# A change to a kernel

A Trainium2 kernel in raw Bass. Each change is traced through the code before it is run; then its result is given, and at the end why.

## The inputs

The reference program's inputs, by name, type and shape:

~~~text
L0_attn_hidden_states: float32 [16, 256, 128]
L0_attn_Wq: float32 [128, 128]
L0_attn_bq: float32 [128]
L0_attn_Wk: float32 [128, 128]
L0_attn_bk: float32 [128]
L0_attn_Wv: float32 [128, 128]
L0_attn_bv: float32 [128]
L0_attn_W1: float32 [128, 128]
L0_attn_b1: float32 [128]
L0_attn_W2: float32 [128, 16]
L0_attn_b2: float32 [16]
L0_ffn_router_w: float32 [32, 128]
L0_ffn_router_bias: float32 [32]
L0_ffn_gate_w: float32 [32, 128, 128]
L0_ffn_up_w: float32 [32, 128, 128]
L0_ffn_down_w: float32 [32, 128, 128]
L0_ffn_sgate_w: float32 [512, 128]
L0_ffn_sup_w: float32 [512, 128]
L0_ffn_sdown_w: float32 [128, 512]
L1_attn_ln1_g: float32 [128]
L1_attn_ln1_b: float32 [128]
L1_attn_ln2_g: float32 [128]
L1_attn_ln2_b: float32 [128]
L1_attn_time_decay: float32 [128]
L1_attn_time_first: float32 [128]
L1_attn_time_mix_k: float32 [128]
L1_attn_time_mix_v: float32 [128]
L1_attn_time_mix_r: float32 [128]
L1_attn_att_Wk: float32 [128, 128]
L1_attn_att_Wv: float32 [128, 128]
L1_attn_att_Wr: float32 [128, 128]
L1_attn_att_Wo: float32 [128, 128]
L1_attn_cm_k: float32 [128]
L1_attn_cm_r: float32 [128]
L1_attn_ffn_Wk: float32 [512, 128]
L1_attn_ffn_Wr: float32 [128, 128]
L1_attn_ffn_Wv: float32 [128, 512]
L1_ffn_shared_w1: float32 [512, 128]
L1_ffn_shared_w2: float32 [128, 512]
L1_ffn_experts_w1: float32 [8, 512, 128]
L1_ffn_experts_w2: float32 [8, 128, 512]
L1_ffn_gate_w: float32 [8, 128]
~~~

## The kernel

This version passes the check below. Parts that the changes do not touch are left out, as marked.

~~~python
import itertools
from contextlib import ExitStack
import numpy as np
import concourse.bass as bass
from concourse import mybir
F32 = mybir.dt.float32
F32R = mybir.dt.float32r
BF16 = mybir.dt.bfloat16
I32 = mybir.dt.int32
ALU = mybir.AluOpType
ACT = mybir.ActivationFunctionType
AX = mybir.AxisListType
P = 128
NB, T = 16, 256
TILES = NB * T // P
GROUPS = 8
TPG = TILES // GROUPS
GW = TPG * P
BPG = GW // T
TPB = T // P
N = TILES * P
# ... lines 22 to 33 left out
LN_EPS = 1e-5
# ... lines 35 to 37 left out
FROM = 1
# ... lines 39 to 56 left out
def together(*streams):
    streams = list(streams)
    while streams:
        for x in list(streams):
            if next(x, streams) is streams:
                streams.remove(x)
class Chain:
    def __init__(self, eng, sem, base=0):
        self.eng, self.sem, self.base, self.n = eng, sem, base, 0
    def mark(self, ins):
        self.n += 1
        ins.then_inc(self.sem, 1)
    def wait(self):
        self.eng.wait_ge(self.sem, FROM + self.base + self.n)
    def link(self, ins):
        self.mark(ins)
        self.wait()
def build(nc, a, out):
    top = ExitStack()
    with top:
# ... lines 77 to 80 left out
        def ready_semaphores(n):
            engines = (nc.sync, nc.scalar, nc.vector, nc.gpsimd, nc.tensor)
            for i in range(n):
                ready.append(nc.alloc_semaphore(f"ready_{next(serial)}"))
                engines[i % len(engines)].sem_inc(ready[-1], FROM)
# ... lines 86 to 89 left out
        def plain_semaphore(name):
            taken.append(nc.alloc_semaphore(f"{name}_{next(serial)}"))
# ... lines 92 to 98 left out
        serial = itertools.count()
        ready_semaphores(100)
        x_tok = keep("x_tok", N)
# ... lines 102 to 105 left out
        stats = keep("stats", TILES * 6)
        mean = keep("mean", TILES)
        rstd = keep("rstd", TILES)
        spread = keep("spread", TILES)
        root_tmp = keep("root_tmp", 2 * TILES)
# ... lines 111 to 114 left out
        def row_stats(dve, src, done):
            with dve.Fori(0, GROUPS) as g:
                for t in range(TPG):
                    nc.vector.bn_stats(at(stats, g * (TPG * 6) + t * 6, 6),
                                       at(src, g * GW + t * P)).then_inc(done, 1)
            dve.wait_ge(done, FROM + TILES)
        def merge_stats(c, st, mean_, var_, tmp_, count):
            s = st.rearrange("p (t s) -> p t s", s=6)
            c.mark(nc.vector.tensor_tensor(mean_, s[:, :, 1], s[:, :, 4], ALU.add))
            c.link(nc.vector.tensor_tensor(tmp_, s[:, :, 1], s[:, :, 4], ALU.subtract))
            c.mark(nc.vector.tensor_scalar(mean_, mean_, 0.5, None, ALU.mult))
            c.link(nc.vector.tensor_tensor(tmp_, tmp_, tmp_, ALU.mult))
# ... lines 127 to 132 stand in the diff
            for _ in range(ROOT_STEPS):
                c.wait()
                c.mark(nc.vector.tensor_tensor(tmp, y, y, ALU.mult))
                yield
                c.wait()
                c.mark(nc.vector.scalar_tensor_tensor(tmp, tmp, -0.5, v, ALU.mult, ALU.mult))
                yield
                c.wait()
                c.mark(nc.vector.scalar_tensor_tensor(y, tmp, 1.5, y, ALU.add, ALU.mult))
                yield
            c.wait()
        def inverse_root(c, y, v, tmp):
            for _ in inverse_root_steps(c, y, v, tmp):
                pass
        def merged_root(c, st, mean_, rstd_, tmp_):
            merge_stats(c, st, mean_, rstd_, tmp_, P // 2)
            c.link(nc.vector.tensor_scalar(tmp_, rstd_, 1.0 / P, LN_EPS, ALU.mult, ALU.add))
            inverse_root(c, rstd_, tmp_, root_tmp[:, 0:rstd_.shape[1]])
        def group_root_steps(c, st, mv, rstd_, var_, tmp):
            for t in range(TPG):
                c.mark(nc.vector.bn_aggr(mv[:, 2 * t:2 * t + 2], st[:, t * 6:t * 6 + 6]))
            yield
            c.wait()
            c.mark(nc.vector.tensor_scalar(var_[:, :], mv[:, :].rearrange("p (t s) -> p t s", s=2)[:, :, 1], LN_EPS, None,
                                           ALU.add))
            yield
            c.wait()
            yield from inverse_root_steps(c, rstd_[:, :], var_[:, :], tmp)
        def group_stats(c, src, st):
            for t in range(TPG):
                c.mark(nc.vector.bn_stats(st[:, t * 6:t * 6 + 6], src[:, t * P:(t + 1) * P]))
        def group_root(c, src, st, mv, rstd_, var_):
            group_stats(c, src, st)
            c.wait()
            for _ in group_root_steps(c, st, mv, rstd_, var_, root_tmp[:, 0:TPG]):
                pass
        def norm_dve(dve, c, src, stats_done):
            row_stats(dve, src, stats_done)
            merged_root(c, stats[:, :], mean[:, :], rstd[:, :], spread[:, :])
        def norm_rows(dve, src, dst, done, tiles=TPG):
            with dve.Fori(0, GROUPS) as g:
                for t in range(TPG):
                    last = nc.vector.tensor_scalar(
                        at(dst, g * GW + t * P), at(src, g * GW + t * P),
                        at(mean, g * TPG + t, 1), at(rstd, g * TPG + t, 1), ALU.subtract, ALU.mult)
# ... lines 178 to 198 left out
        with ExitStack() as s:
            loaded, made = semaphore("x_loaded"), semaphore("constants_made")
            with nc.Block() as block:
                @block.sync
                def _(sp):
# ... lines 204 to 207 left out
                def _(dve):
                    nc.vector.memset(ones[:, :], 1.0)
                @block.gpsimd
                def _(pool):
# ... lines 212 to 224 left out
def attention0(nc, a, env):
    x_tok, y_tok, h_tok = env["x_tok"], env["y_tok"], env["h_tok"]
    ident, ones = env["ident"], env["ones"]
    phase = ExitStack()
    with phase:
# ... lines 230 to 238 left out
        with ExitStack() as s:
# ... lines 240 to 249 left out
            h_fm = tb("h_fm", N)
# ... lines 251 to 259 left out
            rows_ready, fm_ps, fm_sb = sem("rows_ready"), sem("fm_ps"), sem("fm_sb")
            v_ps, v_sb = sem("v_ps"), sem("v_sb")
            qk_ps, qk_sb, turned_ps, turned_sb = map(sem, ("qk_ps", "qk_sb", "turned_ps", "turned_sb"))
# ... lines 263 to 272 left out
            with nc.Block() as block:
                @block.sync
                def _(sp):
# ... lines 276 to 288 left out
                def _(pool):
# ... lines 290 to 295 left out
                def _(pe):
                    env["transposes"](pe, h_tok, ps[6:8], rows_ready, fm_ps, fm_sb)
                    pe.wait_ge(weights, FROM + WLOADS * 16)
                    pe.wait_ge(fm_sb, FROM + GROUPS)
# ... lines 300 to 347 left out
                def _(act):
                    with act.Fori(0, GROUPS // 2) as g2:
                        for u in range(2):
                            act.wait_ge(fm_ps, FROM + g2 * 2 + u + 1)
                            nc.scalar.activation(at(h_fm, g2 * (2 * GW) + u * GW, GW), ps[6 + u][:, :],
                                                 ACT.Copy).then_inc(fm_sb, 1)
                    for n in range(2 * NTURN):
# ... lines 355 to 357 left out
                        nc.scalar.activation(
                            dst[:, hq * TPG:(hq + 1) * TPG, half * NB // 2:(half + 1) * NB // 2, :],
                            ps[2 + n % 2][:, :].rearrange("p (h b t) -> p h b t", h=TPG, t=HI),
                            ACT.Copy).then_inc(turned_sb, 1)
# ... lines 362 to 369 left out
                def _(dve):
# ... lines 371 to 385 left out
                    def centre(g):
# ... lines 387 to 393 left out
                        c.wait()
# ... lines 395 to 403 left out
                        c.wait()
                        dve.sem_inc(centred, 1)
# ... lines 406 to 426 left out
        with ExitStack() as s:
# ... lines 428 to 459 left out
            stats = env["stats"]
            HALF = HEADS // 2
            HV = PARTS * VC
            with nc.Block() as block:
                @block.vector
                def _(dve):
# ... lines 466 to 473 left out
                    with dve.Fori(0, NB) as b_:
# ... lines 475 to 480 left out
                        dve.sem_inc(qk_rows, 1)
# ... lines 482 to 539 left out
                def _(act):
                    with act.Fori(0, NB) as b_:
# ... lines 542 to 549 left out
                        nc.scalar.activation(at(k_sum, b_ * HEADS, HEADS), pso[1][:, 0:HEADS],
                                             ACT.Copy).then_inc(ksum_sb, 1)
                    with act.Fori(0, NB // 2) as b2_:
                        for u in range(2):
                            act.wait_ge(q_ps_act, FROM + b2_ * QS + u * (QS // 2) + 1)
                            nc.scalar.activation(k_neg[u][:, :], at(k_tok, b2_ * (2 * TPB * HEADS) + u * TPB * HEADS,
                                                                    TPB * HEADS),
                                                 ACT.Copy, scale=-1.0).then_inc(neg_ready, 1)
                            for j in range(TPB):
# ... lines 559 to 570 left out
                                nc.scalar.activation(part[:, :, 0, :], cols[:, :].rearrange(
                                    "p (h r) -> p h r", r=VC), ACT.Copy).then_inc(hi_ready, 1)
# ... lines 573 to 578 left out
                                nc.scalar.activation(part[:, :, 1, :], rest[:, :].rearrange(
                                    "p (h r) -> p h r", r=VC), ACT.Copy).then_inc(mid_ready, 1)
                                signs(1).then_inc(masks_act, 1)
                @block.gpsimd
                def _(pool):
# ... lines 584 to 602 left out
                    with pool.Fori(0, NB // 2) as b2_:
                        for u in range(2):
                            for j in range(TPB):
# ... lines 606 to 619 left out
                                nc.gpsimd.tensor_tensor(r3, c3, part[:, :, 0, :], ALU.subtract).then_inc(rest_ready, 1)
# ... lines 621 to 624 left out
                def _(pe):
# ... lines 626 to 701 left out
def routed(nc, a, env, layer):
    x_tok, y_tok, h_tok, ident = (env[n] for n in ("x_tok", "y_tok", "h_tok", "ident"))
    stats, mean, rstd, spread = (env[n] for n in ("stats", "mean", "rstd", "spread"))
    gated = layer == 0
    E, K, SH, WE = ((E0, K0, SH0, WE0), (E1, K1, CH1, WE1))[layer]
    pre = f"e{layer}_"
    LW = E + 8
    NP, PT, GPP = 2, TILES // 2, GROUPS // 2
    PE_COLS = PT * E
    JT = -(-(K * PT + E - 1) // TPG) * TPG
    JQ = JT // TPG
    QUADS = NP * JQ
# ... lines 714 to 720 stand in the diff
    if gated:
        assert ROWS == ROWS0
        ys.append(env["ys0"])
    OVER = NP - 1 if gated else NP
    with ExitStack() as s:
        def tb(name, cols, dt=F32, rows=P):
            return s.enter_context(nc.sbuf_tensor(pre + name, [rows, cols], dt))
        def bank(name, n=1):
            return s.enter_context(nc.psum_tensor(pre + "ps_" + name, [P, n * GW], F32))
        sem = lambda n: env["semaphore"](pre + n)
        plain = lambda n: env["plain_semaphore"](pre + n)
        SPLIT = (("sgate0", SH * P), ("sup0", SH * P)) if gated else (("sw1", SH * P),)
        w_hi = {n: tb(n + "_hi", c, F32R) for n, c in SPLIT}
        w_lo = {n: tb(n + "_lo", c, F32R) for n, c in SPLIT}
        w_down = tb("w_down", SH * P)
# ... lines 736 to 739 left out
        logits, left = tb("logits", PT * LW), tb("left", PT * LW)
        best, chosen, total = tb("best", PT * 8), tb("chosen", PT * 8), tb("total", PT)
# ... lines 742 to 744 left out
        count, padded, ends, base = (tb(n, E) for n in ("count", "padded", "ends", "base"))
# ... lines 746 to 756 left out
        OWN = 4 if gated else GROUPS
        h_hi, h_lo = ([tb(f"{n}{i}", GW, F32R) for i in range(OWN)] for n in ("h_hi", "h_lo"))
        h_fm = [tb(f"h_fm{i}", GW) for i in range(OWN)]
        with ExitStack() as lent:
            def early(name, dt=F32):
                return [lent.enter_context(nc.sbuf_tensor(f"{pre}{name}{g}", [P, GW], dt)) for g in range(OWN, GROUPS)]
            h_hi, h_lo, h_fm = h_hi + early("h_hi", F32R), h_lo + early("h_lo", F32R), h_fm + early("h_fm")
# ... lines 764 to 774 left out
        if gated:
# ... lines 776 to 778 left out
            ps_t, ps_l, ps_count, ps_sum = ps_x[0], ps_x[1], ps_h, [ps_y]
        else:
            ps_up, ps_hh, ps_yy = ([bank(f"{n}{i}") for i in range(2)] for n in ("up", "h", "y"))
            ps_x, ps_l = [bank("x")], bank("l")
            ps_t, ps_count, ps_sum = ps_x[0], ps_hh[0], ps_yy
# ... lines 784 to 789 stand in the diff
            sem, ("shifted", "exped", "mask_ready", "counted", "summed", "ranked", "placed", "owner_ready", "owner_ps"))
        dve_own, gate_ps, up_ps, silu_ready, hidden_ready, sum_ps, sum_out = map(
            sem, ("dve_own", "gate_ps", "up_ps", "silu_ready", "hidden_ready", "sum_ps", "sum_out"))
# ... lines 793 to 796 left out
        x_ps, x_sb, first_ps, t_silu, t_hidden, h_ps, h_sb, y_ps, y_sb = map(
# ... lines 798 to 802 left out
        def tile(x, t):
            return x[:, t * P:(t + 1) * P]
        def group(x, g):
            return x[:, g * GW:(g + 1) * GW]
        with nc.Block() as block:
            @block.sync
            def _(sp):
# ... lines 810 to 827 left out
                for n in range(QUADS + LAG):
                    if n < QUADS:
                        part, q = divmod(n, JQ)
                        if q == 0:
                            for g in range(part * GPP, (part + 1) * GPP):
# ... lines 833 to 843 left out
                if not gated:
                    for g in range(GROUPS):
                        sp.wait_ge(x_ready, FROM + g + 1)
                        sp.dma_start(env["out"][g * BPG:(g + 1) * BPG].rearrange("b (u p) c -> p b u c", p=P),
                                     group(x_tok, g).rearrange("p (b u c) -> p b u c", u=TPB, c=P)).then_inc(
# ... lines 849 to 855 left out
            def _(pool):
# ... lines 857 to 862 left out
                nc.gpsimd.memset(flow3[:, :, 1:PT], 1.0).then_inc(constants, 1)
# ... lines 864 to 868 left out
                for i, (n, c) in enumerate(SPLIT):
# ... lines 870 to 872 left out
                    nc.gpsimd.tensor_tensor(w_lo[n][:, :], w_stage[i][:, :], w_hi[n][:, :].bitcast(F32),
                                            ALU.subtract).then_inc(lo_made, 1)
                pool.wait_ge(cleared, FROM + 16 * NP)
                for part in range(NP):
                    pool.wait_ge(placed, FROM + part + 1)
                    for t in range(part * PT, (part + 1) * PT):
# ... lines 879 to 884 left out
                for part in range(OVER):
# ... lines 886 to 888 left out
                    for t in range(part * PT, (part + 1) * PT):
# ... lines 890 to 897 left out
                        if t % TPG == TPG - 1 and g % GPP:
                            env["residual_add"](pool, g - 1, normed, x_ready)
                    env["residual_add"](pool, (part + 1) * GPP - 1, normed, x_ready)
            @block.tensor
            def _(pe):
                def turn(g):
                    pe.wait_ge(h_ready, FROM + g + 1)
                    pe.wait_ge(fm_sb, FROM + g)
                    for t in range(TPG):
                        last = nc.tensor.transpose(ps_t[:, t * P:(t + 1) * P], tile(h_tok, g * TPG + t), ident[:, :])
                    last.then_inc(fm_ps, 1)
                def route(g):
                    if g == 0:
                        pe.wait_ge(small, FROM + (32 if gated else 16))
                    pe.wait_ge(fm_sb, FROM + g + 1)
# ... lines 913 to 919 stand in the diff
                    last.then_inc(logit_ps, 1)
                def totals(part):
                    if part == 0:
                        pe.wait_ge(constants, FROM + 7)
                    pe.wait_ge(mask_ready, FROM + part + 1)
                    nc.tensor.matmul(ps_count[:, 0:PE_COLS], ones_bf[:, :], M.rearrange("p t e -> p e t"),
                                     start=True, stop=True).then_inc(counted, 1)
                def ranks(part):
                    pe.wait_ge(summed, FROM + part + 1)
                    nc.tensor.matmul(ps_count[:, 0:PE_COLS], later[:, :], mask[:, :], start=True, stop=True).then_inc(ranked, 1)
                def owners(part):
                    pe.wait_ge(owner_ready, FROM + part + 1)
                    nc.tensor.matmul(ps_l[0:1, 0:P], owner[:, :], ident[:, :], start=True, stop=True).then_inc(owner_ps, 1)
                def products(dst, name, o, g):
                    wh, wl = w_hi[name][:, o:o + P], w_lo[name][:, o:o + P]
                    nc.tensor.matmul(dst, wl, h_hi[g][:, :], start=True, stop=False)
                    nc.tensor.matmul(dst, wh, h_lo[g][:, :], start=False, stop=False)
                    return nc.tensor.matmul(dst, wh, h_hi[g][:, :], start=False, stop=True)
                def shared_first(n):
                    g, i = divmod(n, SH)
# ... lines 940 to 949 left out
                def shared_second(n):
                    g, i = divmod(n, SH)
# ... lines 952 to 956 left out
                    for t in range(TPG):
                        last = nc.tensor.matmul(ps_sum[g % len(ps_sum)][:, t * P:(t + 1) * P],
                                                hidden[n % 2][:, t * P:(t + 1) * P], w_down[:, i * P:(i + 1) * P],
                                                start=(i == 0 and t == 0), stop=(i == SH - 1), skip_group_check=True)
                    last.then_inc(sum_ps, 1)
                def unit(n):
                    shared_first(n)
                    if n:
                        shared_second(n - 1)
                for g in range(GPP + 1):
                    if g < GPP:
# ... lines 968 to 985 stand in the diff
                        ranks(1)
                    if n == AT_OWNERS:
                        owners(1)
                shared_second(SU - 1)
                pe.wait_ge(sum_out, FROM + GROUPS)
                cols = [[pe.alloc_register(f"{pre}col{i}_{t}") for t in range(TPG)] for i in range(2)]
# ... lines 992 to 1073 left out
            def combine_slot(n):
                part, i = divmod(n, JQ if gated else JT)
                i -= 4 if gated else 10
                return (part - 1) * PT + i if part and 0 <= i < PT else None
# ... lines 1078 to 1081 left out
            def _(act):
                def norm_y(g):
                    if g == 0:
                        act.wait_ge(y_scaled, FROM + 1)
                    for t in range(g * TPG, (g + 1) * TPG):
                        last = nc.scalar.activation(tile(y_tok, t), tile(y_tok, t), ACT.Identity,
# ... lines 1088 to 1103 stand in the diff
                    nc.scalar.activation(dst, dst, ACT.Exp).then_inc(exped, 1)
                def shared(n):
                    if gated:
                        act.wait_ge(gate_ps, FROM + n + 1)
                        act.wait_ge(hidden_ready, FROM + max(n - 1, 0))
                        nc.scalar.activation(silu[n % 2][:, :], ps_gu[n % 2][:, 0:GW], ACT.Silu).then_inc(silu_ready, 1)
                    else:
# ... lines 1111 to 1135 stand in the diff
                    act.wait_ge(x_ps, FROM + q + 1)
                    act.wait_ge(first_ps, FROM + max(q - 1, 0) * (1 if gated else TPG))
                    nc.scalar.activation(x_turned[q % 2][:, :], ps_x[q % len(ps_x)][:, :], ACT.Copy).then_inc(x_sb, 1)
                def silu_out(n):
# ... lines 1140 to 1148 left out
                def h_out(n):
                    act.wait_ge(h_ps, FROM + n + 1)
                    act.wait_ge(y_ps, FROM + max(n - 1, 0))
                    nc.scalar.activation(h_turned[n % 2][:, :], (ps_h if gated else ps_hh[n % 2])[:, :],
                                         ACT.Copy).then_inc(h_sb, 1)
# ... lines 1154 to 1160 left out
                    if gated and n + 1 < QUADS:
                        x_out(n + 1)
                    if not gated and n % TPG == 1 and n // TPG + 1 < QUADS:
                        x_out(n // TPG + 1)
# ... lines 1165 to 1184 stand in the diff
                    dve.wait_ge(logit_ps, FROM + (part + 1) * GPP)
                    src = ps_l[:, 0:PE_COLS].rearrange("p (t e) -> p t e", e=E)
                    if gated:
                        ins = nc.vector.tensor_tensor(L[:, :, 0:E], src, bias[:, :].unsqueeze(1).broadcast_to([P, PT, E]),
# ... lines 1189 to 1193 left out
                def choose(part):
                    t0, t1 = part * PT, (part + 1) * PT
                    g = G[:, t0:t1]
                    logits_in(part)
                    yield
                    for t in range(PT):
                        c.mark(nc.vector.max(B[:, t], L[:, t, 0:E]))
                        if t % 8 == 7:
                            yield
                    c.wait()
                    first = B[:, :, 0:1].broadcast_to([P, PT, E])
                    nc.vector.tensor_tensor(g, L[:, :, 0:E], first, ALU.subtract).then_inc(shifted, 1)
                    c.link(nc.vector.tensor_copy(C[:, :, 0:K], B[:, :, 0:K]))
                    for t in range(PT):
                        c.mark(nc.vector.match_replace(R[:, t], C[:, t], L[:, t], -OUTSIDE))
                        if t % 4 == 3:
                            yield
                    c.wait()
                    c.link(nc.vector.tensor_tensor(M, L[:, :, 0:E], R[:, :, 0:E], ALU.not_equal))
                    dve.sem_inc(mask_ready, 1)
                def shares(part):
                    g = G[:, part * PT:(part + 1) * PT]
# ... lines 1216 to 1220 left out
                    c.link(nc.vector.tensor_tensor(g, g, total[:, :].unsqueeze(2).broadcast_to([P, PT, E]), ALU.mult))
                def bases(part):
                    dve.wait_ge(counted, FROM + part + 1)
                    here = ps_count[:, 0:PE_COLS]
                    tot = here.rearrange("p (e t) -> p e t", t=PT)
                    c.link(nc.vector.tensor_reduce(count[:, :], tot, axis=AX.X, op=ALU.add))
                    c.link(nc.vector.tensor_scalar(padded[:, :], count[:, :], P / 2 - 0.5, BIG, ALU.add, ALU.add))
                    c.link(nc.vector.tensor_scalar(padded[:, :], padded[:, :], BIG, None, ALU.subtract))
                    c.link(nc.vector.tensor_tensor_scan(ends[:, :], one_row[:, :], padded[:, :], 0.0, ALU.mult, ALU.add))
                    c.link(nc.vector.tensor_tensor(base[:, :], ends[:, :], padded[:, :], ALU.subtract))
                    c.link(nc.vector.tensor_tensor(tot[:, :, 0], tot[:, :, 0], base[:, :], ALU.add))
                    c.link(nc.vector.tensor_tensor_scan(upto[:, :], flow[:, :], here, 0.0, ALU.mult, ALU.add))
                    dve.sem_inc(summed, 1)
                def place(part):
                    t0, t1 = part * PT, (part + 1) * PT
                    rank = ps_count[:, 0:PE_COLS].rearrange("p (t e) -> p t e", e=E)
                    c.mark(nc.vector.tensor_scalar(below[:, :], ends[:, :], tile_start[:, :], 0.0, ALU.subtract, ALU.is_le))
                    dve.wait_ge(ranked, FROM + part + 1)
                    c.link(nc.vector.tensor_tensor(PL[:, t0:t1], upto[:, :].rearrange("p (e t) -> p t e", t=PT), rank, ALU.add))
                    c.link(nc.vector.scalar_tensor_tensor(PL[:, t0:t1], PL[:, t0:t1], 1.0, M, ALU.add, ALU.mult))
                    for t in range(t0, t1):
                        c.mark(nc.vector.max(P8[:, t], PL[:, t]))
                    c.wait()
                    c.link(nc.vector.tensor_scalar(rows_of[:, t0 * K:t1 * K].rearrange("p (t k) -> p t k", k=K),
                                                   P8[:, t0:t1, 0:K], -1.0, None, ALU.add))
                    dve.sem_inc(placed, 1)
                    c.link(nc.vector.tensor_reduce(owner[:, :], below[:, :], axis=AX.X, op=ALU.add))
                    c.link(nc.vector.tensor_scalar(owner[:, :], owner[:, :], float(E - 1), float(WE), ALU.min, ALU.mult))
                    dve.sem_inc(owner_ready, 1)
# ... lines 1250 to 1255 stand in the diff
                    pick3 = pick[:, :].rearrange("p (t e) -> p t e", e=E)
                    for k in range(K):
                        c.link(nc.vector.tensor_tensor(pick3, PL[:, t0:t1], P8[:, t0:t1, k:k + 1].broadcast_to([P, PT, E]),
                                                       ALU.is_equal))
                        c.link(nc.vector.tensor_tensor(pick3, pick3, g, ALU.mult))
                        c.link(nc.vector.tensor_reduce(weight[:, k * TILES + t0:k * TILES + t1], pick3, axis=AX.X, op=ALU.add))
                        yield
                def shared(n):
                    dve.wait_ge(silu_ready, FROM + n + 1)
                    dve.wait_ge(up_ps, FROM + n + 1)
                    dve.wait_ge(sum_ps, FROM + max(n - 1, 0))
                    nc.vector.tensor_tensor(hidden[n % 2][:, :], ps_gu[n % 2][:, GW:2 * GW], silu[n % 2][:, :],
                                            ALU.mult).then_inc(hidden_ready, 1)
                def shared_out(g):
                    dve.wait_ge(sum_ps, FROM + (g + 1) * SH)
                    nc.vector.tensor_copy(group(y_tok, g), ps_sum[g % len(ps_sum)][:, :]).then_inc(sum_out, 1)
                c.mark(nc.vector.memset(L[:, :, E:LW], OUTSIDE))
                c.mark(nc.vector.memset(chosen[:, :], OUTSIDE))
# ... lines 1274 to 1297 stand in the diff
                        shared(n)
                        if n % SH == 0 and n:
                            shared_out(n // SH - 1)
                        if n < 16:
                            next(second, None)
                        if n == AT_TOTALS - 1:
                            for _ in second:
# ... lines 1305 to 1309 left out
                        if n == AT_OWNERS + 1:
                            table(1)
                            shares(1)
# ... lines 1313 to 1320 stand in the diff
                        if g == 5:
                            bases(1)
                        if g == 6:
# ... lines 1324 to 1329 left out
                cc = Chain(dve, own)
                def combine(t):
# ... lines 1332 to 1341 left out
                    first = g % GPP == 0
# ... lines 1343 to 1347 left out
                def x_stats(g):
                    dve.wait_ge(x_ready, FROM + g + 1)
                    for t in range(g * TPG, (g + 1) * TPG):
                        nc.vector.bn_stats(stats[:, t * 6:t * 6 + 6], tile(x_tok, t)).then_inc(x_stats_done, 1)
                def finish_part(part):
                    if gated:
                        x_stats((part + 1) * GPP - 1)
# ... lines 1355 to 1384 left out
                if gated:
                    dve.wait_ge(x_stats_done, FROM + PT)
                else:
                    finish_part(NP - 1)
def rwkv(nc, a, env):
    x_tok, y_tok, h_tok, ident = env["x_tok"], env["y_tok"], env["h_tok"], env["ident"]
    stats, mean, spread, root_tmp = (env[n] for n in ("stats", "mean", "spread", "root_tmp"))
# ... lines 1392 to 1395 left out
    with ExitStack() as s:
        def tb(name, cols, dt=F32, rows=P):
            return s.enter_context(nc.sbuf_tensor("c_" + name, [rows, cols], dt))
        def pair(name, cols):
# ... lines 1400 to 1404 left out
        sem = lambda n: env["semaphore"]("c_" + n)
# ... lines 1406 to 1411 left out
        rstd, scale1 = roots[:, 0:TILES], roots[:, TILES:2 * TILES]
# ... lines 1413 to 1425 left out
        ps_t = [bank(f"t{i}") for i in range(2)]
# ... lines 1427 to 1429 left out
        GPP, PT, GB = GROUPS // 2, TILES // 2, 2 * TPG
# ... lines 1431 to 1436 left out
        combined, tail_own, t_scaled, t_normed = map(sem, ("combined", "tail_own", "t_scaled", "t_normed"))
        shared2, rests_made, weights_made = map(sem, ("shared2", "rests_made", "weights_made"))
        FEEDS = ("cm_k", "cm_r")
        loaded, derived, chain0, scaled1 = map(sem, ("loaded", "derived", "chain0", "scaled1"))
# ... lines 1441 to 1448 left out
        peak_own, out_own, norm_own = map(sem, ("peak_own", "out_own", "norm_own"))
# ... lines 1450 to 1452 left out
        def tile(x, g, t):
            return x[:, (g * TPG + t) * P:(g * TPG + t + 1) * P]
        def col(x, g, t):
            return x[:, g * TPG + t:g * TPG + t + 1]
        with nc.Block() as block:
            @block.sync
            def _(sp):
# ... lines 1460 to 1463 left out
            def _(dve):
# ... lines 1465 to 1472 left out
                def row_scales(t0, t1):
# ... lines 1474 to 1487 left out
                    dve.sem_inc(scaled1, 1)
# ... lines 1489 to 1492 left out
                c0.wait()
                dve.sem_inc(rests_made, 1)
# ... lines 1495 to 1498 left out
                c0.wait()
                dve.sem_inc(weights_made, 1)
# ... lines 1501 to 1514 left out
                def peaks(g):
# ... lines 1516 to 1523 left out
                    cp.wait()
                    dve.wait_ge(widened, FROM + g)
                    nc.vector.scalar_tensor_tensor(b3(gaps[:, :]), k3, vec["time_first"][:, :], was, ALU.add,
                                                   ALU.subtract).then_inc(gaps_made, 1)
                def output_sums(g):
# ... lines 1529 to 1537 left out
                    co.wait()
# ... lines 1539 to 1542 left out
                    co.wait()
# ... lines 1544 to 1550 left out
                    co.wait()
# ... lines 1552 to 1555 left out
                    co.wait()
                    co.mark(nc.vector.tensor_tensor(num[:, :], num[:, :], put, ALU.add))
                    yield
                def output_ratio(g):
                    co.mark(nc.vector.reciprocal(den[:, :], den[:, :]))
                    co.wait()
# ... lines 1562 to 1564 left out
                def attended(g):
# ... lines 1566 to 1572 left out
                    cn.wait()
# ... lines 1574 to 1582 left out
                def rows_out(g):
# ... lines 1584 to 1588 left out
                    for t in range(TPG):
                        o = (g * TPG + t) * 6
                        nc.vector.bn_stats(stats[:, o:o + 6], tile(y_tok, g, t)).then_inc(stats_done, 1)
                        yield
                ct = Chain(dve, tail_own)
                def gathered_in(j):
                    g = GPP + j
                    for t in range(g * TPG, (g + 1) * TPG):
                        dve.wait_ge(gathered[t % GB], 16 * K0 * ((t - PT) // GB + 1))
# ... lines 1598 to 1606 left out
                    ct.wait()
                    dve.sem_inc(combined, TPG)
                    env["group_stats"](ct, group(y_tok, g), t_stats)
                def tail_root(j):
                    ct.wait()
# ... lines 1612 to 1614 left out
                def tail_added(j):
# ... lines 1616 to 1619 left out
                    ct.wait()
# ... lines 1621 to 1624 left out
                    ct.wait()
# ... lines 1626 to 1648 left out
            def _(act):
                nc.scalar.activation(decay[:, :], vec["time_decay"][:, :], ACT.Exp).then_inc(derived, 1)
                def rows_in(g):
                    act.wait_ge(scaled1, FROM + (1 if g < GPP else (g - GPP) // 2 + 2))
# ... lines 1653 to 1692 left out
                def exps(g):
                    act.wait_ge(gaps_made, FROM + g + 1)
                    e = ex[g % 2]
                    nc.scalar.activation(e[:, 0:GW], gaps[:, :], ACT.Relu, bias=turn_back[:, :])
                    nc.scalar.activation(e[:, GW:2 * GW], gaps[:, :], ACT.Relu, scale=-1.0)
                    nc.scalar.activation(e[:, 2 * GW:3 * GW], gaps[:, :], ACT.Relu, bias=turn_at[:, :], scale=-1.0)
                    nc.scalar.activation(e[:, 3 * GW:4 * GW], gaps[:, :], ACT.Relu).then_inc(widened, 1)
                    act.wait_ge(widened, FROM + g + 1)
                    nc.scalar.activation(e[:, :], e[:, :], ACT.Exp, scale=-1.0).then_inc(exped, 1)
# ... lines 1702 to 1740 left out
            def _(pool):
                for t in range(PT, TILES):
                    if t - PT >= GB:
                        pool.wait_ge(combined, FROM + ((t - PT - GB) // TPG + 1) * TPG)
# ... lines 1745 to 1750 left out
            def _(pe):
                def turn(src, g, ready, bank_, read, done):
                    pe.wait_ge(ready, FROM + g + 1)
                    pe.wait_ge(read, FROM + g)
                    for t in range(TPG):
                        last = nc.tensor.transpose(bank_[:, t * P:(t + 1) * P], tile(src, g, t), ident[:, :])
                    last.then_inc(done, 1)
# ... lines 1758 to 1815 left out
def laid_out(d):
# ... lines 1817 to 1840 left out
    second = f("L1_ffn_experts_w2").reshape(E1, P, CH1, P).transpose(3, 0, 2, 1).reshape(P, E1, -1)
# ... lines 1842 to 1853 left out
~~~

## The check

Each version is built for the chip and then run in the instruction-level simulator with its race detector on. The run must end, and the outputs must be finite and agree with the reference within bounds. A version can fail by a data race, a semaphore race, a deadlock, NaN or inf, wrong values, a read of memory that it has not written, or a refusal by the build. The simulator fills memory that was never written with NaN and refuses most reads of bytes that still belong to an earlier tile.

## Change 1, to the kernel above

~~~diff
--- before.py
+++ after.py
@@ -127,6 +127,23 @@
             c.mark(nc.vector.tensor_tensor(var_, s[:, :, 2], s[:, :, 5], ALU.add))
             c.link(nc.vector.tensor_scalar(tmp_, tmp_, count / 2, None, ALU.mult))
             c.link(nc.vector.tensor_tensor(var_, var_, tmp_, ALU.add))
+        def merge_steps(c, st, mean_, var_, tmp_, count):
+            s = st.rearrange("p (t s) -> p t s", s=6)
+            c.mark(nc.vector.tensor_tensor(mean_, s[:, :, 1], s[:, :, 4], ALU.add))
+            c.mark(nc.vector.tensor_tensor(tmp_, s[:, :, 1], s[:, :, 4], ALU.subtract))
+            yield
+            c.wait()
+            c.mark(nc.vector.tensor_scalar(mean_, mean_, 0.5, None, ALU.mult))
+            c.mark(nc.vector.tensor_tensor(tmp_, tmp_, tmp_, ALU.mult))
+            c.mark(nc.vector.tensor_tensor(var_, s[:, :, 2], s[:, :, 5], ALU.add))
+            yield
+            c.wait()
+            c.mark(nc.vector.tensor_scalar(tmp_, tmp_, count / 2, None, ALU.mult))
+            yield
+            c.wait()
+            c.mark(nc.vector.tensor_tensor(var_, var_, tmp_, ALU.add))
+            yield
+            c.wait()
         def inverse_root_steps(c, y, v, tmp):
             c.mark(nc.vector.tensor_scalar(y.bitcast(I32), v.bitcast(I32), -0.5, ROOT_SEED, ALU.mult, ALU.add))
             yield
@@ -714,7 +731,7 @@
     ROWS = JT * P
     SU = GROUPS * SH
     XB, YB, GB, LAG = 4, 4, 4 if gated else 8, 5
-    EARLY = 0 if gated else 2 * SH
+    TURN_AT = (4, 7, 10, 13)
     AT_TOTALS, AT_RANKS, AT_OWNERS = (17, 19, 22) if gated else (19, 23, 27)
     xs = [nc.dram_tensor(f"{pre}xs{i}", (ROWS, P), F32, kind="Internal").ap() for i in range(NP)]
     ys = [nc.dram_tensor(f"{pre}ys{i}", (ROWS, P), F32, kind="Internal").ap() for i in range(1 if gated else NP)]
@@ -784,6 +801,7 @@
         small, big, staged, cleared, zeros_made = map(sem, ("small", "big", "staged", "cleared", "zeros_made"))
         hi_made, lo_made, constants = map(sem, ("hi_made", "lo_made", "constants"))
         y_scaled, y_normed, x_added, x_scaled = map(sem, ("y_scaled", "y_normed", "x_added", "x_scaled"))
+        stats_own, root_own, hi_sb, table_read = map(sem, ("stats_own", "root_own", "hi_sb", "table_read"))
         h_ready, fm_ps, fm_sb, lo_sb, logit_ps, logit_sb = map(
             sem, ("h_ready", "fm_ps", "fm_sb", "lo_sb", "logit_ps", "logit_sb"))
         shifted, exped, mask_ready, counted, summed, ranked, placed, owner_ready, owner_ps = map(
@@ -913,7 +931,7 @@
                     i = g % GPP
                     if i == 0 and g:
                         pe.wait_ge(owner_ps, FROM + g // GPP)
-                        pe.wait_ge(placed, FROM + g // GPP)
+                        pe.wait_ge(table_read, FROM + g // GPP)
                     for t in range(TPG):
                         last = nc.tensor.matmul(ps_l[:, (i * TPG + t) * E:(i * TPG + t + 1) * E],
                                                 h_fm[g][:, t * P:(t + 1) * P], router[:, :], start=True, stop=True)
@@ -968,18 +986,28 @@
                         turn(g)
                     if g:
                         route(g - 1)
-                for n in range(EARLY):
+                if gated:
+                    turn(GPP)
+                    turn(GPP + 1)
+                    totals(0)
+                    ranks(0)
+                    owners(0)
+                    for g in range(GPP, GROUPS):
+                        if g >= GPP + 2:
+                            turn(g)
+                        route(g)
+                else:
+                    totals(0)
+                    unit(0)
+                    ranks(0)
+                    unit(1)
+                    owners(0)
+                for n in range(0 if gated else 2, SU):
                     unit(n)
-                totals(0)
-                ranks(0)
-                owners(0)
-                for g in range(GPP, GROUPS + 1):
-                    if g < GROUPS:
-                        turn(g)
-                    if g > GPP:
-                        route(g - 1)
-                for n in range(EARLY, SU):
-                    unit(n)
+                    if not gated and n in TURN_AT:
+                        turn(GPP + TURN_AT.index(n))
+                    if not gated and n - 2 in TURN_AT:
+                        route(GPP + TURN_AT.index(n - 2))
                     if n == AT_TOTALS:
                         totals(1)
                     if n == AT_RANKS:
@@ -1088,16 +1116,17 @@
                                                     bias=shift_y[:, t:t + 1], scale=scale_y[:, t:t + 1])
                     last.then_inc(y_normed, 1)
                 def norm_x(g):
-                    if g % GPP == 0:
-                        act.wait_ge(x_scaled, FROM + g // GPP + 1)
+                    act.wait_ge(x_scaled, FROM + g // 2 + 1)
                     for t in range(g * TPG, (g + 1) * TPG):
                         last = nc.scalar.activation(tile(h_tok, t), tile(x_tok, t), ACT.Identity,
                                                     bias=shift_x[:, t:t + 1], scale=rstd[:, t:t + 1])
                     last.then_inc(h_ready, 1)
                 def turned(g):
                     act.wait_ge(fm_ps, FROM + g + 1)
-                    nc.scalar.activation(h_hi[g][:, :], ps_t[:, :], ACT.Copy)
                     nc.scalar.activation(h_fm[g][:, :], ps_t[:, :], ACT.Copy).then_inc(fm_sb, 1)
+                def high(g):
+                    act.wait_ge(fm_sb, FROM + g + 1)
+                    nc.scalar.activation(h_hi[g][:, :], h_fm[g][:, :], ACT.Copy).then_inc(hi_sb, 1)
                 def exps(part):
                     act.wait_ge(shifted, FROM + part + 1)
                     dst = G[:, part * PT:(part + 1) * PT]
@@ -1111,25 +1140,46 @@
                         act.wait_ge(up_ps, FROM + n + 1)
                         act.wait_ge(sum_ps, FROM + max(n - 1, 0))
                         nc.scalar.activation(hidden[n % 2][:, :], ps_up[n % 2][:, :], ACT.Silu).then_inc(hidden_ready, 1)
-                def prepare(part):
-                    groups_ = range(part * GPP, (part + 1) * GPP)
-                    for g in groups_:
+                for g in range(GPP + 2):
+                    norm_y(g)
+                norm_x(0)
+                for g in range(GPP):
+                    if g + 1 < GPP:
+                        norm_x(g + 1)
+                    turned(g)
+                if gated:
+                    norm_x(GPP)
+                    norm_x(GPP + 1)
+                    turned(GPP)
+                    turned(GPP + 1)
+                    for g in range(GPP + 2):
+                        high(g)
+                    exps(0)
+                    for g in range(GPP + 2, GROUPS):
                         norm_y(g)
-                    for g in groups_:
+                    for g in range(GPP + 2, GROUPS):
                         norm_x(g)
                         turned(g)
-                prepare(0)
-                if gated:
+                        high(g)
+                    for n in range(SU):
+                        shared(n)
+                        if n == 4:
+                            exps(1)
+                else:
+                    for g in range(GPP):
+                        high(g)
                     exps(0)
-                for n in range(EARLY):
-                    shared(n)
-                if not gated:
-                    exps(0)
-                prepare(1)
-                for n in range(EARLY, SU):
-                    shared(n)
-                    if n == (4 if gated else 11):
-                        exps(1)
+                    for g in range(GPP + 2, GROUPS):
+                        norm_y(g)
+                    for n in range(SU):
+                        shared(n)
+                        if n + 2 in TURN_AT:
+                            norm_x(GPP + TURN_AT.index(n + 2))
+                        if n in TURN_AT:
+                            turned(GPP + TURN_AT.index(n))
+                            high(GPP + TURN_AT.index(n))
+                        if n == 17:
+                            exps(1)
                 act.wait_ge(hidden_ready, FROM + SU)
                 act.wait_ge(sum_ps, FROM + SU)
                 def x_out(q):
@@ -1165,20 +1215,31 @@
             @block.vector
             def _(dve):
                 c = Chain(dve, dve_own)
+                cs, cr = Chain(dve, stats_own), Chain(dve, root_own)
                 def add_x(g):
                     dve.wait_ge(y_normed, FROM + g + 1)
                     nc.vector.tensor_tensor(group(x_tok, g), group(x_tok, g), group(y_tok, g), ALU.add).then_inc(x_added, 1)
+                    yield
                     dve.wait_ge(x_added, FROM + g + 1)
                     for t in range(g * TPG, (g + 1) * TPG):
-                        c.mark(nc.vector.bn_stats(stats[:, t * 6:t * 6 + 6], tile(x_tok, t)))
-                def x_scales(part):
-                    t0, t1 = part * PT, (part + 1) * PT
-                    c.wait()
-                    env["merged_root"](c, stats[:, t0 * 6:t1 * 6], mean[:, t0:t1], rstd[:, t0:t1], spread[:, t0:t1])
+                        cs.mark(nc.vector.bn_stats(stats[:, t * 6:t * 6 + 6], tile(x_tok, t)))
+                        yield
+                def x_scales(pair):
+                    t0, t1 = 2 * pair * TPG, 2 * (pair + 1) * TPG
+                    own_var, own_tmp = rstd[:, t0:t1], spread[:, t0:t1]
+                    cs.wait()
+                    yield from env["merge_steps"](cr, stats[:, t0 * 6:t1 * 6], mean[:, t0:t1], own_var, own_tmp, P // 2)
+                    cr.mark(nc.vector.tensor_scalar(own_tmp, own_var, 1.0 / P, LN_EPS, ALU.mult, ALU.add))
+                    yield
+                    cr.wait()
+                    yield from env["inverse_root_steps"](cr, rstd[:, t0:t1], own_tmp, env["root_tmp"][:, t0:t1])
                     nc.vector.scalar_tensor_tensor(shift_x[:, t0:t1], mean[:, t0:t1], -1.0, rstd[:, t0:t1], ALU.mult,
                                                    ALU.mult).then_inc(x_scaled, 1)
+                def adds(*which):
+                    for g in which:
+                        yield from add_x(g)
                 def split(g):
-                    dve.wait_ge(fm_sb, FROM + g + 1)
+                    dve.wait_ge(hi_sb, FROM + g + 1)
                     nc.vector.tensor_tensor(h_lo[g][:, :], h_fm[g][:, :], h_hi[g][:, :].bitcast(F32),
                                             ALU.subtract).then_inc(lo_sb, 1)
                 def logits_in(part):
@@ -1250,6 +1311,7 @@
                 def table(part):
                     dve.wait_ge(owner_ps, FROM + part + 1)
                     c.link(nc.vector.tensor_copy(tile_cols[:, part * JT:(part + 1) * JT], ps_l[0:1, 0:JT]))
+                    dve.sem_inc(table_read, 1)
                 def weigh(part):
                     t0, t1 = part * PT, (part + 1) * PT
                     g = G[:, t0:t1]
@@ -1274,24 +1336,27 @@
                 env["merged_root"](c, stats[:, :], mean[:, :], scale_y[:, :], spread[:, :])
                 c.link(nc.vector.scalar_tensor_tensor(shift_y[:, :], mean[:, :], -1.0, scale_y[:, :], ALU.mult, ALU.mult))
                 dve.sem_inc(y_scaled, 1)
-                for g in range(GPP):
-                    add_x(g)
-                x_scales(0)
+                together(adds(0, 1))
+                together(x_scales(0), adds(2, 3))
+                together(x_scales(1), adds(4, 5))
+                together(x_scales(2))
                 dve.wait_ge(small, FROM + (32 if gated else 16))
-                for g in range(0 if gated else GPP):
-                    split(g)
                 for _ in choose(0):
                     pass
+                if not gated:
+                    split(0)
                 dve.wait_ge(constants, FROM + 7)
                 bases(0)
                 place(0)
                 table(0)
+                for g in range(0 if gated else 1, GPP):
+                    split(g)
                 shares(0)
-                for g in range(GPP, GROUPS):
-                    add_x(g)
-                x_scales(1)
-                for g in range(0 if gated else GPP, GROUPS):
-                    split(g)
+                together(adds(6, 7))
+                together(x_scales(3))
+                if gated:
+                    for g in range(GPP, GROUPS):
+                        split(g)
                 second = choose(1)
                 if gated:
                     for n in range(SU):
@@ -1313,8 +1378,11 @@
                 else:
                     for g in range(1, GROUPS):
                         shared_out(g - 1)
-                        for _ in range(6 if g >= 2 else 0):
-                            next(second, None)
+                        if g == 1:
+                            split(GPP)
+                            split(GPP + 1)
+                        if g in (2, 3):
+                            split(GPP + g)
                         if g == 4:
                             for _ in second:
                                 pass
~~~

### Trace

**Step 1. Hunks in order.**
- `merge_steps`: generator form of `merge_stats` over stats, mean, var and tmp.
- `EARLY` removed; `TURN_AT = (4, 7, 10, 13)` added.
- New semaphores: `stats_own`, `root_own`, `hi_sb`, `table_read`.
- `route`: the wait on `placed` becomes `table_read`, guarding `ps_l`.
- PE order: gated turns 4 and 5 go before `totals(0)`. Ungated units start before `ranks(0)`, and turns and routes 4..7 sit among the units.
- ACT: `norm_x` waits `x_scaled` per pair of groups; `turned` fills only `h_fm`; `high` fills `h_hi` from `h_fm`; the order is new.
- DVE: `add_x` and `x_scales` become generators on chains `cs` and `cr`; `split` waits `hi_sb`; `table` increments `table_read`; the main order is new.

**Step 2. Hazards in `merge_steps` and `x_scales`.** Does each dependent operation have a wait before it? First `mean_` and `tmp_` are written, then `c.wait()`. Next come `mean_*0.5`, `tmp_*tmp_` and `var_`, which write three different buffers, then a wait. Then `tmp_` is scaled, wait, `var_+tmp_`, wait. After that `own_tmp` is made from `own_var`, followed by `cr.wait()`. The root writes `rstd`, which holds the old variance, but its only reader was waited for. `inverse_root_steps` ends in `c.wait()`, so `shift_x` reads finished `mean` and `rstd`. The formula matches `merged_root`: `P // 2`, `1.0 / P`, `LN_EPS`.

**Step 3. Interleaving by `together`.** `adds(0, 1)` emits 8 `cs` marks. In `together(x_scales(0), adds(2, 3))` the first `next` runs `cs.wait()` at FROM+8, before any mark of groups 2 and 3. It then reads stats tiles 0..7 while `bn_stats` writes tiles 8..15: disjoint. Pair 1 waits FROM+16 and reads 8..15 against writes to 16..23. Pair 3 reads tiles 24..31 after `together(adds(6, 7))`, waiting FROM+32. `root_tmp[:, t0:t1]` reaches 32 of 64 columns. Chains `cs` and `cr` have separate semaphores, and every wait asks for exactly the marks issued so far by the one engine that increments it. `add_x` waits `x_added` after its yield, before `bn_stats` reads `x_tok`. Stats of y were consumed under linked `c` operations first.

**Step 4. `norm_x`.** Groups 0,1 wait FROM+1; 2,3 FROM+2; 4,5 FROM+3; 6,7 FROM+4. `x_scaled` gets four increments, each after its pair's values are complete. Before `norm_x(0)`, ACT issues `norm_y(0..5)`, which supplies `adds(4, 5)`. `x_scales(2)` precedes `choose(0)`, so gated `norm_x(4)` and `norm_x(5)` need no later work.

**Step 5. `h_hi` and `ps_t`.** `turned(g)` makes one read of `ps_t` and increments `fm_sb`; `turn(g+1)` waits `fm_sb` at FROM+g+1, so the bank is not rewritten early. ACT reading its own `h_fm` is closed by `act.wait_ge(fm_sb, FROM + g + 1)`. `split` waits `hi_sb`, which follows `fm_sb`, covering both inputs. PE reads `h_hi`; the waits inside `shared_first` are left out. Any wait on `lo_sb` covers `hi_sb`, as `split` increments `lo_sb` after it; the printed lines show no other path.

**Step 6. `ps_l` reuse.** Formerly `x_scales(1)` came after `table(0)`; now group 4 can be normalised before it. Can `route(4)` overwrite the owner row before the copy? `table(0)` links its `tensor_copy`, then runs `dve.sem_inc(table_read, 1)`, and `route(4)` waits FROM+1. The second increment belongs to `table(1)`. Dropping `placed` loses nothing on this bank, since logits 0 were read before the mask and `owner_ps` came later. This closes it.

**Step 7. Gated order.** PE does turns 0..3 and routes 0..3, turn 4, turn 5 (`fm_sb` FROM+5), then `totals(0)`. ACT reaches `turned(4)`, `turned(5)`, `high(0..5)` and then `exps(0)`, which needs `shifted` from `choose(0)`, needing only `logit_ps` 4. DVE passes `table(0)`, `split(0..3)` with `hi_sb` up to 4, and `shares(0)` after `exps(0)`. `adds(6, 7)` needs `norm_y(6)` and `norm_y(7)`, which ACT issues after `exps(0)`. `x_scales(3)` releases `norm_x(6)`; PE turn 6 waits `fm_sb` 6. No cycle.

**Step 8. Ungated start.** The tail points 19, 23 and 27 fit SH=4, SU=32 (the constant's line is left out). `unit(0)` needs `lo_sb` 1: `split(0)` stands before `bases(0)` and needs `high(0)`, which ACT issues before `exps(0)`. `unit(1)` has `shared_second(0)`, needing ACT `shared(0)`, after `exps(0)` and `norm_y(6..7)`; all are free once `choose(0)` ends. Then `owners(0)` releases `table(0)`, and `split(1..3)` precede the demand of `unit(4)`. `ps_count` is `ps_hh[0]`, apart from `ps_up` and `ps_yy`.

**Step 9. Ungated middle.** ACT `norm_x(4)` follows `shared(2)`; PE `turn(4)` follows `unit(4)`; ACT `turned(4)` follows `shared(4)`, whose `up_ps` 5 is in `unit(4)`. `route(4)` follows `unit(6)`. `turn(5)` at n=7 finds `norm_x(5)` after `shared(5)`. `norm_x(6)` after `shared(8)` needs `x_scaled` 4, issued before any `shared_out`. The last, `turn(7)`, is at n=13 and `route(7)` at n=15.

**Step 10. DVE against `sum_out`.** At g=1, `shared_out(0)` is before `split(4)` and `split(5)`, so group 2's bank is free for PE while `high(5)` comes after `shared(7)`. At g=2, `shared_out(1)` precedes `split(6)`, which needs `shared(10)`. At g=3, `shared_out(2)` precedes `split(7)`, which needs `shared(13)`; that unit's second half writes group 3 and needs only two sums out. `unit(16)` has `lo_sb` 5.

**Step 11. Second choice.** At g=4 `shared_out(3)` needs `sum_ps` 16, made in `unit(16)`, after `route(7)`. All of `choose(1)` then runs; it gives `shifted` 2 to ACT's `exps(1)` after `shared(17)`, and `mask_ready` 2 to `totals(1)` at 19. `bases(1)` at g=5 needs `sum_ps` 20, from `unit(20)`, and `summed` feeds `ranks(1)` at 23. `place(1)` reuses `owner`, whose PE read ended before `table(0)`.

**Step 12. Names and resources.** `env["merge_steps"]` and `env["inverse_root_steps"]` depend on how `env` is made, which is left out; `env["out"]` names an argument of `build`, consistent with a whole scope being passed. Four more semaphores come from a supply whose total is left out; the Trainium skill's architecture page gives 256 per core. No SBUF or PSUM tile is added. The Copy from SBUF fp32 to the F32R tile and the strided fp32 vector operands are ordinary accesses.

**Step 13. Weighing.** No printed fault is found. The riskiest new access is `route(4)` writing `ps_l` near `table(0)`'s read, closed by `pe.wait_ge(table_read, FROM + g // GPP)`. Remaining doubt lies in unseen waits, the `env` contents and the semaphore supply. The forecast is a pass.

Verdict before the run: it passes the check (chance of passing: 83 in 100).

### Result

The version passed the check. It also gave the right result on a Trainium2 chip.

## Why change 1 passed

A near version failed with a data race:

~~~text
PsumBankConflict: PSUM bank conflict (core 0): PE WRITE(e0_ps_x1) and the earlier DVE READ(e0_ps_x1) both use PSUM bank 5, partitions 0-31, and nothing orders them: the earlier instruction is DVE instruction #827 and engine PE is only synchronized with DVE instructions through #826.
Prior Instruction I-8479 : DVE TensorCopy wait:S[ready_170]>=2 out=[dt.int32@e0_tile_cols_set:[[192, 1], [1, 96]]] in=[dt.float32@e0_ps_x1_set:[[512, 1], [1, 96]]]  update:S[ready_169]++1
[cut]
~~~

From that version to this one:

~~~diff
--- before.py
+++ after.py
@@ -802,5 +802,5 @@
         hi_made, lo_made, constants = map(sem, ("hi_made", "lo_made", "constants"))
         y_scaled, y_normed, x_added, x_scaled = map(sem, ("y_scaled", "y_normed", "x_added", "x_scaled"))
-        stats_own, root_own, hi_sb = map(sem, ("stats_own", "root_own", "hi_sb"))
+        stats_own, root_own, hi_sb, table_read = map(sem, ("stats_own", "root_own", "hi_sb", "table_read"))
         h_ready, fm_ps, fm_sb, lo_sb, logit_ps, logit_sb = map(
             sem, ("h_ready", "fm_ps", "fm_sb", "lo_sb", "logit_ps", "logit_sb"))
@@ -932,5 +932,5 @@
                     if i == 0 and g:
                         pe.wait_ge(owner_ps, FROM + g // GPP)
-                        pe.wait_ge(placed, FROM + g // GPP)
+                        pe.wait_ge(table_read, FROM + g // GPP)
                     for t in range(TPG):
                         last = nc.tensor.matmul(ps_l[:, (i * TPG + t) * E:(i * TPG + t + 1) * E],
@@ -1312,4 +1312,5 @@
                     dve.wait_ge(owner_ps, FROM + part + 1)
                     c.link(nc.vector.tensor_copy(tile_cols[:, part * JT:(part + 1) * JT], ps_l[0:1, 0:JT]))
+                    dve.sem_inc(table_read, 1)
                 def weigh(part):
                     t0, t1 = part * PT, (part + 1) * PT
~~~

The change moves `turn(GPP)` and `turn(GPP + 1)` ahead of `totals(0)`. With `x_scales(2)` now issued before `choose(0)`, the layer-0 `route(4)` can reach bank `ps_l` soon after `owners(0)`, while `table(0)` is still copying the owner row out of it. In the kernel before the change, `route(4)` waited for `fm_sb`. That hung on `norm_x(4)` and the second `x_scaled`, which came from `x_scales(1)`, issued after `table(0)`. That chain ordered the read, and it is now gone.

The near version still waited on `placed`, incremented in `place(part)` before `table(part)`. `owner_ps` shows only that PE wrote the row. The message names the gap: DVE #827, the TensorCopy from `e0_ps_x1` into `e0_tile_cols`, is unordered with a PE write, and PE knows DVE only through #826.

Here `c.link` waits for that copy to finish. Only then does `dve.sem_inc(table_read, 1)` run, and `route` waits for `FROM + g // GPP`. The wait inside `link` matters, because the PSUM page says that a sequencer increment alone does not show completion. The deciding rule is on the same page and in the message: a PE write and a DVE read on one bank and quadrant must be ordered, whatever their addresses.

The trace in hindsight. The forecast was right. Step 6 decided it: it asked whether `route(4)` could overwrite the row before the copy, named the lost order through `x_scales(1)`, and closed it with `table_read`. Step 8's SH=4 and SU=32, used through steps 9 to 11, rest on a left-out line. Step 5 left the waits in `shared_first` open, and step 12 left open the contents of `env` and the semaphore supply. The pass settles for the simulator that both env names resolve, that the semaphores suffice and that the unseen waits hold on this run. The right result on the chip is a separate run and agrees.

To carry over. When work is moved earlier on one engine, list each PSUM bank it writes and find a wait that follows the last read of the old contents. A semaphore from an earlier stage of the reader, such as `placed`, does not cover a later copy.
